# A change to a kernel

A Trainium2 kernel in raw Bass. Each change is traced through the code before it is run; then its result is given, and at the end why.

## The inputs

The reference program's inputs, by name, type and shape:

~~~text
L0_attn_a_hidden_states: float32 [8, 1024, 128]
L0_attn_a_conv_w: float32 [128, 4]
L0_attn_a_Wq: float32 [128, 64]
L0_attn_a_Wk: float32 [128, 64]
L0_attn_a_Wv: float32 [128, 128]
L0_attn_a_Wb: float32 [128, 4]
L0_attn_a_Wg: float32 [128, 128]
L0_attn_a_norm_w: float32 [32]
L0_attn_a_Wo: float32 [128, 128]
L0_attn_b_W_rkv: float32 [128, 384]
L0_attn_b_b_rkv: float32 [384]
L0_attn_b_W_o: float32 [128, 128]
L0_attn_b_b_o: float32 [128]
L0_attn_b_nu_log: float32 [128]
L0_attn_b_gamma_log: float32 [128]
L0_ffn_router_w: float32 [8, 128]
L0_ffn_w_fc: float32 [8, 128, 512]
L0_ffn_b_fc: float32 [8, 512]
L0_ffn_w_proj: float32 [8, 512, 128]
L0_ffn_b_proj: float32 [8, 128]
~~~

## The kernel

This version passes the check below. Parts that the changes do not touch are left out, as marked.

~~~python
from contextlib import ExitStack
import concourse.bass as bass
from concourse import mybir
F32 = mybir.dt.float32
F32R = mybir.dt.float32r
U32 = mybir.dt.uint32
ALU = mybir.AluOpType
ACT = mybir.ActivationFunctionType
AXX = mybir.AxisListType.X
P = 128
D = 128
HEADS = 4
DK = 16
DKP = 32
DV = 32
RH = DV + DK
C = 32
Q = P // C
SUB = 16
# ... lines 20 to 23 left out
def bc(ap, axis, n):
    v = ap.unsqueeze(axis)
    shape = list(v.shape)
    shape[axis] = n
    return v.to_broadcast(shape)
class Chain:
    def __init__(self, eng, sem):
        self.eng, self.sem, self.base, self.k = eng, sem, 0, 0
    def mark(self, ins):
        ins.then_inc(self.sem, 1)
        self.k += 1
        return self.k
    def link(self, ins):
        self.mark(ins)
# ... lines 38 to 46 left out
def hybrid_kernel(nc, ap, out, phases=4):
    assert phases == 4
    B, L, _ = ap["hidden"].shape
    NB = B * L // P
    BPB = L // P
    E, _, HID = ap["w_fc"].shape
# ... lines 53 to 57 left out
    SPARE = E * CAP
# ... lines 59 to 65 left out
    assert GPB == 2 and B == 2 * Q and L == B * P
    CG = BPB // 2
    NCK = L // C
    NPROJ = 2 * HEADS * DK + 2 * HEADS * DV + HEADS
    KW = HEADS * DK
    KQ, V0, G0, B0 = 2 * HEADS * DK, 2 * HEADS * DK, 2 * HEADS * DK + HEADS * DV, NPROJ - HEADS
    ctx = ExitStack()
    with ctx:
# ... lines 74 to 76 left out
        def sb1(name, shape, dt=F32):
            return delta_ctx.enter_context(nc.sbuf_tensor(name, [P] + shape, dt))
        def sem(name):
            return ctx.enter_context(nc.semaphore(name))
        ps = ctx.enter_context(nc.psum_tensor("ps", [P, 8, 512], F32))
# ... lines 82 to 85 left out
        m_p = sb("m_p", [C])
# ... lines 87 to 99 left out
        normw = sb("normw", [DV])
# ... lines 101 to 114 left out
        before = sb("before", [P])
# ... lines 116 to 122 left out
        yT = sb1("yT", [2, 2, Q, 3 + P])
        hT = sb1("hT", [2, Q, P])
        hS = sb1("hS", [CG, 2, Q, C])
        kqv = sb1("kqv", [BPB, G0])
        gs = sb1("gs", [4, BPB, HEADS * DV])
        th = sb1("th", [BPB, HEADS])
        beta = sb1("beta", [BPB, HEADS])
        nbeta = sb1("nbeta", [BPB, HEADS])
        sq = sb1("sq", [BPB, KQ])
        ss = sb1("ss", [BPB, 2 * HEADS])
        rn = sb1("rn", [BPB, 2 * HEADS])
        kn = sb1("kn", [3, BPB, KW])
        qn = sb1("qn", [BPB, KW])
        R = sb1("R", [2, BPB, HEADS, RH])
        kT = sb1("kT", [CG, P])
        qT = sb1("qT", [3, CG, P])
        kqm = sb1("kqm", [CG, 2, 2, P])
        gp = sb1("gp", [3, BPB, HEADS, C])
        n_c = sb1("n_c", [BPB, HEADS, C])
# ... lines 142 to 148 stand in the diff
        wT = sb1("wT", [2, CG, P])
        vp = sb1("vp", [2, 2, HEADS * DV])
        S = sb1("S", [2, Q, 2 * DV])
        oq = sb1("oq", [2, 2, HEADS * DV])
        o = sb1("o", [2, BPB, HEADS * DV])
        osq = sb1("osq", [GB, P])
        ro = sb1("ro", [2, GB * HEADS])
        oT = sb1("oT", [GT])
        def flat(v):
            return v.rearrange("p s t -> p (s t)")
        def diagonal_blocks(t, i, what):
            start, dims = {
                "lm -> ml": (0, [[1, i], [C, i]]),
                "row": (i, [[C, i]]),
                "row out": (C * i, [[1, i]]),
            }[what]
            return bass.AP(tensor=t[:, :, :].tensor, offset=t[:, :, :].offset + start,
                           ap=[list(t[:, :, :].ap[0]), [SUB * C + SUB, 2]] + dims)
# ... lines 167 to 182 left out
        at = sb("at", [2, BPB, E])
# ... lines 184 to 219 left out
        l_const = sb("l_const", [2])
        carry = sb("carry", [B])
        wblob = nc.dram_tensor("wblob", [E, P, WB], F32, kind="Internal").ap()
        xs = nc.dram_tensor("xs", [SPARE + GT, ROW], F32, kind="Internal").ap()
        res = [nc.dram_tensor(f"res{m}", [2 * B * L, D], F32, kind="Internal").ap() for m in range(2)]
        SEMS = {}
        def s(name):
            if name not in SEMS:
                SEMS[name] = sem(name)
            return SEMS[name]
        block = ctx.enter_context(nc.Block())
# ... lines 231 to 239 stand in the diff
        WS0, QS0, KV0 = 0, 2 * DV, 0
        def rows_of(k):
            return slice(C * k, C * k + C)
        N_W = 17
        N_PREP = 2 * E
        def puts(t, p):
            return (t + 1 - p) // 2
        def prep_in(sp, k):
            e, kind = divmod(k, 2)
            if k >= 2:
                sp.wait_ge(s("p_lo"), k - 1)
# ... lines 251 to 254 left out
        def _(sp):
            def load_group(g):
                for r in range(2):
                    for j in range(Q):
                        src = ap["hidden"][Q * r + j, g * P:(g + 1) * P, :].rearrange("(c t) d -> t c d", t=C)
                        sp.dma_start(x_g[rows_of(j), g, :, r, :], src).then_inc(s(f"x_in{g % 2}"), 16)
            load_group(0)
            kw = HEADS * DK
            vw = HEADS * DV
# ... lines 264 to 290 left out
            def moe_sync(m):
# ... lines 292 to 306 left out
                for t in range(m * NT, (m + 1) * NT):
                    b, k = t % XB, t - m * NT
                    row = sp.value_load(tab_u[0:1, 0, k:k + 1], min_val=0, max_val=SPARE)
# ... lines 310 to 313 left out
                    sp.dma_start(xt[:, b], xs[bass.ds(row, GT), :].rearrange("(p j) c -> p j c", j=GB))\
# ... lines 315 to 333 left out
            for b in range(B):
                sp.wait_ge(s("r_took"), B + b + 1)
                for r in range(2):
                    for j in range(Q):
                        dst = out[Q * r + j, b * P:(b + 1) * P, :].rearrange("(c t) d -> t c d", t=C)
                        sp.dma_start(dst, x_g[rows_of(j), b, :, r, :]).then_inc(s("stored"), 16)
            sp.wait_ge(s("stored"), 16 * B * B)
        @block.gpsimd
        def _(pool):
# ... lines 343 to 348 left out
            pool.memset(t_p[:, :, :], 0.0)
# ... lines 350 to 352 left out
            t_diag = t_p[:, :, :]
            pool.affine_select(out=t_diag, in_=t_diag, compare_op=ALU.not_equal, fill=1.0,
                               base=0, pattern=[[1, C], [-1, C]], channel_multiplier=0)
# ... lines 356 to 376 left out
            for q in range(Q):
                r = slice(C * q, C * q + C)
                ins = pool.affine_select(out=m_p[r, :], in_=m_p[r, :], compare_op=ALU.is_ge, fill=0.0,
                                         base=0, pattern=[[1, C]], channel_multiplier=-1)
# ... lines 381 to 386 left out
            def stage_a(g, t):
                if t == A_NORM + 5:
                    pool.wait_ge(s("d_ss"), g + 1)
                    pool.tensor_tensor(rn[:, :, :], ss[:, :, :],
                                       neg_half[:, 0:2 * HEADS * BPB].rearrange("p (n h) -> p n h", n=BPB),
                                       ALU.pow).then_inc(s("d_rn"), 1)
            def post(g, half, t):
                k = t - POST[half]
                if k == 0:
                    gs4 = gs[:, g % 4, half * GB:(half + 1) * GB, :].rearrange("p n (h d) -> p (n h) d", d=DV)
                    pool.wait_ge(s("d_kqv"), (g + 1) * BPB)
                    pool.tensor_tensor(gs4, gs4, bc(normw[:, :], 1, GB * HEADS), ALU.mult).then_inc(s("d_gw"), 1)
                if k == 2:
                    pool.wait_ge(s("d_oss"), g * GPB + half + 1)
                    pool.tensor_tensor(ro[:, half], ro[:, half], neg_half[:, 0:GB * HEADS], ALU.pow)\
# ... lines 402 to 405 left out
            ch.link(pool.tensor_scalar(lam[:, 2:3], lam[:, 2:3], -1.0, None, ALU.mult))
# ... lines 407 to 409 left out
            pool.tensor_scalar(half_br[:, :], b_rkv[:, 0:1], 0.5, None, ALU.mult).then_inc(s("lam_ready"), 1)
# ... lines 411 to 436 left out
            def moe_pool(m):
                def sm(name):
                    return s(f"moe_{name}")
                for t in range(m * NT, (m + 1) * NT):
                    pool.wait_ge(sm("row"), t + 1)
# ... lines 442 to 455 left out
        def _(ve):
# ... lines 457 to 468 left out
            def normalise(n0, nb, rstd_sem, rstd_at, y_sem):
                ve.wait_ge(s(rstd_sem), rstd_at)
                for j in range(nb):
                    ve.tensor_scalar(y[:, j, :], x[:, bass.ds(n0 + j, 1), :].rearrange("p a c -> p (a c)"),
                                     mv[:, j, 0:1], rstd[:, j:j + 1], ALU.subtract, ALU.mult).then_inc(s(y_sem), 1)
            marks = {}
            def stage_l(g, t):
# ... lines 476 to 481 left out
                if 0 <= r < 2:
                    cv = hT[:, r]
                    src = yT[:, g % 2, r, :, k:k + P]
                    if k == 0:
# ... lines 486 to 488 left out
                        marks["conv"] = ch.mark(ve.tensor_scalar(cv, src, conv_w[:, 0:1], None, ALU.mult))
                    else:
                        ch.wait(marks["conv"])
                        ins = ve.scalar_tensor_tensor(cv, src, conv_w[:, k:k + 1], cv, ALU.mult, ALU.add)
                        if k < 3:
                            marks["conv"] = ch.mark(ins)
                        else:
                            ins.then_inc(s("d_conv"), 1)
            def stage_a(g, t):
                for half in range(GPB):
                    hb = slice(half * GB, (half + 1) * GB)
                    if t == A_NORM + 2 + half:
                        ve.wait_ge(s("d_sq"), g * GPB + half + 1)
                        marks["ss"] = ch.mark(ve.tensor_reduce(ss[:, hb], sq[:, hb].rearrange("p n (h d) -> p n h d", d=DK),
                                                               AXX, ALU.add))
                if t == A_NORM + 4:
                    ch.wait(marks["ss"])
                    ve.tensor_scalar(ss[:, :, :], ss[:, :, :], NORM_MIN_SQ, None, ALU.max).then_inc(s("d_ss"), 1)
                for k, (dst, c0, h0) in enumerate(((kn[:, g % 3], 0, 0), (qn[:, :, :], KW, HEADS))):
                    if t == A_KN + k:
                        ve.wait_ge(s("d_rn"), g + 1)
                        ve.tensor_tensor(dst.rearrange("p n (h d) -> p n h d", d=DK),
                                         kqv[:, :, c0:c0 + KW].rearrange("p n (h d) -> p n h d", d=DK),
                                         bc(rn[:, :, h0:h0 + HEADS], 3, DK), ALU.mult).then_inc(s("d_kn"), 1)
                if t == A_R:
                    ve.tensor_scalar(beta[:, :, :], th[:, :, :], 0.5, 0.5, ALU.mult, ALU.add)
                    marks["beta"] = ch.mark(ve.tensor_scalar(nbeta[:, :, :], th[:, :, :], -0.5, -0.5, ALU.mult, ALU.add))
                for half in range(GPB):
                    hb = slice(half * GB, (half + 1) * GB)
                    if t == A_R + 1 + half:
                        ch.wait(marks["beta"])
                        if g >= 2:
                            ve.wait_ge(s("d_uwp"), (g - 1) * CG)
                        ve.tensor_tensor(R[:, g % 2, hb, :, 0:DV],
                                         kqv[:, hb, V0:V0 + HEADS * DV].rearrange("p n (h d) -> p n h d", d=DV),
                                         bc(beta[:, hb, :], 3, DV), ALU.mult)
                if t == A_R + 3:
                    ve.wait_ge(s("d_kn"), 2 * g + 1)
                    ve.tensor_tensor(R[:, g % 2, :, :, DV:RH], kn[:, g % 3].rearrange("p n (h d) -> p n h d", d=DK),
                                     bc(beta[:, :, :], 3, DK), ALU.mult).then_inc(s("d_R"), 1)
                c, odd = divmod(t - A_GRAM, 2)
                if 0 <= c < CG and not odd:
                    ve.wait_ge(s("d_gram"), g * CG + c + 1)
                    both = slice(2 * c, 2 * c + 2)
                    grams = ps[:, 0:4, 0:P].rearrange("p b (h z t) -> p b h z t", h=2, z=2)
                    ve.tensor_tensor(n_c[:, both].rearrange("p n (a h) t -> p (n a) h t", h=2), grams[:, :, :, 0],
                                     bc(nbeta[:, both].rearrange("p n (a h) -> p (n a) h", h=2), 3, C), ALU.mult)
                    ve.tensor_tensor(gp[:, g % 3, both].rearrange("p n (a h) t -> p (n a) h t", h=2), grams[:, :, :, 1],
                                     bc(bc(m_p[:, :], 1, 2), 1, 4), ALU.mult).then_inc(s("d_gp"), 1)
            def row_of_inverse(g, t, step):
                i = t - B_INV + 1
# ... lines 540 to 571 stand in the diff
                    at = g * CG + c
                    both = slice(2 * c, 2 * c + 2)
                    def by_pair(v):
                        return v.rearrange("p n (a d) -> p (n a) d", d=2 * DV)
                    if k == 1:
                        ve.wait_ge(s("d_ws"), at + 1)
                        ve.wait_ge(s("d_uw"), at + 1)
                        ve.tensor_tensor(by_pair(vp[:, at % 2]), by_pair(u[:, g % 2, both]), ps[:, 0:4, WS0:WS0 + 2 * DV],
                                         ALU.subtract).then_inc(s("d_vp"), 1)
                    if k == 3 and at + 1 < NCK:
                        ve.wait_ge(s("d_kv"), at + 1)
                        for h in range(2):
                            cols = slice(DV * h, DV * h + DV)
                            ins = ve.scalar_tensor_tensor(S[:, (at + 1) % 2, :, cols], ps[:, 0:4, KV0 + DV * h:KV0 + DV * h + DV],
                                                          head_of[:, h, 0:1], S[:, at % 2, :, cols], ALU.mult, ALU.add)
                        ins.then_inc(s("d_S"), 1)
                    if k == 5:
                        ve.wait_ge(s("d_pv"), at + 1)
                        ve.wait_ge(s("d_oq"), at + 1)
                        ve.tensor_tensor(o[:, g % 2, both], oq[:, at % 2],
                                         ps[:, BK_O, 0:2 * P].rearrange("p (n d) -> p n d", n=2), ALU.add)\
                            .then_inc(s("d_o"), 1)
            def post(g, half, t):
                k = t - POST[half]
                blocks = slice(half * GB, (half + 1) * GB)
                gs4 = gs[:, g % 4, blocks, :]
                o4 = o[:, g % 2, blocks, :]
                if k == 1:
                    ve.wait_ge(s("d_osq"), g * GPB + half + 1)
                    ch.link(ve.tensor_reduce(ro[:, half], osq[:, :, :].rearrange("p n (h d) -> p (n h) d", d=DV),
                                             AXX, ALU.add))
                    ve.tensor_scalar(ro[:, half], ro[:, half], 1.0 / DV, RMS_EPS, ALU.mult, ALU.add)\
                        .then_inc(s("d_oss"), 1)
                if k == 3:
                    ve.wait_ge(s("d_gw"), g * GPB + half + 1)
                    marks["gs"] = ch.mark(ve.tensor_tensor(gs4, gs4, o4, ALU.mult))
                if k == 5:
                    ch.wait(marks["gs"])
                    ve.wait_ge(s("d_ro"), g * GPB + half + 1)
                    ve.tensor_tensor(o4.rearrange("p n (h d) -> p (n h) d", d=DV),
                                     gs4.rearrange("p n (h d) -> p (n h) d", d=DV),
                                     bc(ro[:, half], 2, DV), ALU.mult).then_inc(s("d_og"), 1)
                if k == 8:
                    ve.wait_ge(s("d_out"), g * GPB + half + 1)
                    xg = x[:, g * BPB + half * GB:g * BPB + (half + 1) * GB, :]
                    ve.tensor_tensor(xg, xg, ps[:, BK_P, :].rearrange("p (n c) -> p n c", n=GB), ALU.add)\
                        .then_inc(s("d_x"), 1)
            def prep_low(i, t):
                k, left = divmod(t - 2, 5)
                if i in (-2, -1) and left == 0 and 0 <= k < E:
                    k += (i + 2) * E
                    ve.wait_ge(s("p_hi"), k + 1)
                    ve.tensor_tensor(hl[:, 1, :], raw[:, k % 2, :], hl[:, 0, :].bitcast(F32), ALU.subtract)\
                        .then_inc(s("p_lo"), 1)
            ve.wait_ge(s("consts"), 1)
            by_head = ident[:, :].rearrange("p (a h d) -> p h a d", h=2, d=DK)
# ... lines 628 to 633 stand in the diff
                    prep_low(i, t)
                    inverse, state = 0 <= i + 1 < B, 0 <= i < B
                    if inverse:
                        row_of_inverse(i + 1, t, 0)
                    if state:
                        stage_c(i, t)
                    if inverse:
                        row_of_inverse(i + 1, t, 1)
                    if 0 <= i - 1 < B:
                        post(i - 1, 1, t)
                    if state:
                        post(i, 0, t)
                    if inverse:
                        stage_b(i + 1, t)
# ... lines 648 to 651 left out
            def route_vector(m):
                def sm(name):
                    return s(f"moe_{name}")
                def normal(g):
# ... lines 656 to 658 left out
                    for j in range(BPB):
                        ve.tensor_scalar(ysc[:, g % 2, j, 0:D], x[:, g % B * BPB + j, :], mv[:, j, 0:1], rstd[:, j:j + 1],
                                         ALU.subtract, ALU.mult).then_inc(sm("y"), 1)
                def choose(g):
# ... lines 663 to 669 left out
                    k = ch.mark(ins)
# ... lines 671 to 673 left out
                    for k in range(2):
                        ins = ve.tensor_tensor(oh[:, k], bc(iota8[:, :], 1, BPB), bc(idxf[:, :, k], 2, E), ALU.is_equal)
                    ch.link(ins)
                    ve.tensor_tensor(hit[:, :, :], oh[:, 0], oh[:, 1], ALU.add).then_inc(sm("hit"), 1)
                def weigh(g):
                    ve.wait_ge(sm("tanh"), g + 1)
                    ve.tensor_scalar(w12[:, 0, :], tnh[:, :], -0.5, 0.5, ALU.mult, ALU.add)
                    ch.link(ve.tensor_scalar(w12[:, 1, :], tnh[:, :], 0.5, 0.5, ALU.mult, ALU.add))
                    for k in range(2):
                        ins = ve.tensor_tensor(ohw[:, k], oh[:, k], bc(w12[:, k, :], 2, E), ALU.mult)
                    ch.link(ins)
                    ch.mark(ve.tensor_tensor(ysc[:, g % 2, :, D:D + E], ohw[:, 0], ohw[:, 1], ALU.add))
                    ch.mark(ve.scalar_tensor_tensor(ysc[:, g % 2, :, TO:TO + E], oh[:, 1], float(B * L),
                                                    bc(ids[:, g % B * BPB:(g % B + 1) * BPB], 2, E), ALU.mult, ALU.add))
                def place(g):
# ... lines 689 to 693 left out
                    ch.link(ve.tensor_tensor_scan(run[:, g % 2].rearrange("p e n -> p (e n)"),
                                                  restart[:, :, :].rearrange("p e n -> p (e n)"),
                                                  tot[:, :, :].rearrange("p e n -> p (e n)"), 0.0, ALU.mult, ALU.add))
# ... lines 697 to 699 left out
                    ch.link(ve.tensor_tensor(at[:, :, :, :], oh[:, :, :, :],
                                             bc(pos[:, :, :].rearrange("p e n -> p n e"), 1, 2), ALU.mult))
                    ch.link(ve.tensor_reduce(slot[:, :, :], at[:, :, :, :], AXX, ALU.add))
# ... lines 703 to 705 left out
                def table():
# ... lines 707 to 709 left out
                    ch.link(ve.tensor_tensor(over[:, :, :], bc(steps[:, :], 1, E), bc(n_e[:, :], 2, B * L // GT), ALU.is_lt))
                    ch.link(ve.tensor_reduce(t_e[:, :], over[:, :, :], AXX, ALU.add))
                    ch.link(ve.tensor_tensor_scan(t_end[:, :], ones_row[:, 0:E], t_e[:, :], 0.0, ALU.mult, ALU.add))
                    ch.link(ve.tensor_tensor(t_at[:, :], t_end[:, :], t_e[:, :], ALU.subtract))
                    ve.tensor_tensor(in_e[:, :, :], bc(tiles[:, :], 2, E), bc(t_at[:, :], 1, NT + 1), ALU.is_ge)
                    ve.tensor_tensor(in_f[:, :, :], bc(tiles[:, :], 2, E), bc(t_end[:, :], 1, NT + 1), ALU.is_ge)
                    ch.link(ve.scalar_tensor_tensor(row0[:, :], t_at[:, :], float(-GT), first[:, :], ALU.mult, ALU.add))
                    ch.link(ve.tensor_tensor(in_e[:, :, :], in_e[:, :, :], in_f[:, :, :], ALU.subtract))
                    ch.link(ve.tensor_tensor(in_f[:, :, :], in_e[:, :, :], bc(iota8[:, :], 1, NT + 1), ALU.mult))
                    ch.link(ve.tensor_reduce(tab[:, 1], in_f[:, :, :], AXX, ALU.add))
                    ch.link(ve.tensor_scalar(row0[:, :], row0[:, :], float(-SPARE), None, ALU.add))
                    ch.link(ve.scalar_tensor_tensor(in_f[:, :, :], bc(tiles[:, :], 2, E), float(GT), bc(row0[:, :], 1, NT + 1),
                                                    ALU.mult, ALU.add))
                    ch.link(ve.tensor_tensor(in_f[:, :, :], in_f[:, :, :], in_e[:, :, :], ALU.mult))
                    ch.link(ve.tensor_reduce(tab[:, 0], in_f[:, :, :], AXX, ALU.add))
# ... lines 725 to 735 left out
            def moe_vector(m):
# ... lines 737 to 744 left out
                def weights(t):
# ... lines 746 to 750 left out
                    own = bc(bc(wb[:, b, OH:OH + E].bitcast(F32), 1, 2), 1, GB)
                    ch.link(ve.tensor_tensor(wsel[:, :, :, :], xt[:, b, :, D:ROW].rearrange("p j (z e) -> p j z e", z=2),
                                             own, ALU.mult))
                    ch.link(ve.tensor_reduce(wts[:, t % IR], wsel[:, :, :, :], AXX, ALU.add))
# ... lines 755 to 763 left out
                def rows(t):
# ... lines 765 to 767 left out
                    ve.tensor_tensor(orow[:, t % 2], ps[:, 6, :].rearrange("p (j c) -> p j c", j=GB),
                                     bc(wts[:, t % IR, :, 0], 2, D), ALU.mult).then_inc(sm("row"), 1)
# ... lines 770 to 772 left out
                for t in range(t0, t1 + 2):
# ... lines 774 to 776 left out
                    for c in range(HC):
                        if t < t1:
                            hidden_low(t, c)
                        if c == 1 and t >= t0 + 2:
                            rows(t - 2)
# ... lines 782 to 791 left out
            def linrec_vector():
# ... lines 793 to 798 left out
                def batch(b, p, first=False, last=False):
                    for half in range(GPB):
                        ve.wait_ge(s("l_k"), b * GPB + half + 1)
                        here = slice(Q * half, Q * half + Q)
                        ins = ve.scalar_tensor_tensor(l_kv[:, here, 1:1 + P],
                                                      ps[:, 4 + 3 * half, :].rearrange("p (q t) -> p q t", t=P),
                                                      b_rkv[:, 2:3], l_k[p][:, here, 1:1 + P], ALU.add, ALU.mult)
                        ins.then_inc(s("l_kv"), 1)
                    ve.wait_ge(s("l_kv"), (b + 1) * GPB)
                    ch.mark(ve.tensor_tensor_scan(flat(l_u1), flat(l_dec), flat(l_kv), 0.0, ALU.mult, ALU.add))
                    ch.mark(ve.tensor_tensor_scan(flat(l_u2), flat(l_dec), flat(l_k[p]), 0.0, ALU.mult, ALU.add))
# ... lines 810 to 815 left out
                    if not last:
                        ch.mark(ve.tensor_copy(l_k[1 - p][:, :, 0:1], l_u2[:, :, P:P + 1]))
                    ch.mark(ve.tensor_copy(carry[:, :], l_u1[:, :, P]))
                    ch.wait()
                    ve.scalar_tensor_tensor(flat(l_u2), flat(l_k[p]), lam[:, 1:2], flat(l_u2), ALU.mult, ALU.add)\
                        .then_inc(s("l_den"), 1)
                    ch.link(ve.scalar_tensor_tensor(flat(l_u1), flat(l_kv), lam[:, 1:2], flat(l_u1), ALU.mult, ALU.add))
                    ch.mark(ve.tensor_copy(l_kv[:, :, 0], carry[:, :]))
# ... lines 824 to 827 left out
                    ch.link(ve.tensor_tensor(flat(l_u1), flat(l_u1), flat(l_u2), ALU.mult))
# ... lines 829 to 831 left out
                    ve.tensor_tensor(l_x.rearrange("p (c q t) -> p c q t", c=CG, t=C),
                                     l_u1[:, :, 1:1 + P].rearrange("p q (c t) -> p c q t", t=C),
                                     l_r[p].rearrange("p (q c t) -> p c q t", c=CG, t=C), ALU.mult).then_inc(s("l_xT"), 1)
# ... lines 835 to 838 left out
                ch.link(ve.tensor_copy(l_dec[:, :, 1:1 + P], lam[:, 0:1].unsqueeze(2).to_broadcast([P, B, P])))
# ... lines 840 to 853 left out
        def _(act):
# ... lines 855 to 866 left out
            def stage_l(g, t):
                for r in range(2):
                    if t == L_T + r:
                        act.wait_ge(s("d_T"), g * GPB + r + 1)
                        tile = ps[:, BK_A, :].rearrange("p (c j t) -> p c j t", c=CG, j=Q)
                        if g + 1 < B:
                            if g >= 1:
                                act.wait_ge(s("d_conv"), (g - 1) * GPB + r + 1)
                            act.copy(yT[:, (g + 1) % 2, r, :, 0:3], tile[:, CG - 1, :, C - 3:C])
                        if g >= 2:
                            act.wait_ge(s("d_conv"), (g - 2) * GPB + r + 1)
                        act.copy(yT[:, g % 2, r, :, 3:3 + P].rearrange("p j (c t) -> p c j t", t=C), tile)\
                            .then_inc(s("d_yT"), 1)
                    if t == L_CONV + 4 * r + 4:
                        act.wait_ge(s("d_conv"), g * GPB + r + 1)
                        act.wait_ge(s("d_proj"), g * BPB)
                        act.activation(hS[:, :, r].rearrange("p c j t -> p j c t"),
                                       hT[:, r].rearrange("p j (c t) -> p j c t", t=C), ACT.Silu).then_inc(s("d_h"), 1)
            def stage_a(g, t):
                n = t - A_PROJ
                if 0 <= n < BPB:
# ... lines 888 to 892 left out
                    bank = (BK_A, BK_B)[n % 2]
                    act.copy(kqv[:, n, :], ps[:, bank, 0:G0])
                    act.activation(th[:, n, :], ps[:, bank, B0:NPROJ], ACT.Tanh, scale=0.5)
                    act.activation(gs[:, g % 4, n, :], ps[:, bank, G0:B0], ACT.Silu).then_inc(s("d_kqv"), 1)
                half = t - (A_NORM + 1)
                if 0 <= half < GPB:
                    hb = slice(half * GB, (half + 1) * GB)
                    act.wait_ge(s("d_kqv"), g * BPB + (half + 1) * GB)
                    act.wait_ge(s("d_ss"), g)
                    act.activation(sq[:, hb], kqv[:, hb, 0:KQ], ACT.Square).then_inc(s("d_sq"), 1)
                for z in range(2):
                    if t == A_KQT + 1 + 2 * z:
# ... lines 905 to 909 left out
                        if z == 0:
                            act.copy(kT[:, :, :], turned)
                        else:
                            if g >= 3:
                                act.wait_ge(s("d_o"), (g - 2) * CG)
                            act.copy(qT[:, g % 3], turned)
# ... lines 916 to 918 left out
            def applied(g, c):
                act.wait_ge(s("d_uwp"), g * CG + c + 1)
                if g >= 2:
                    act.wait_ge(s("d_vp"), (g - 2) * CG + c + 1)
                if g * CG + c >= 2:
                    act.wait_ge(s("d_wT"), g * CG + c - 1)
                uw = ps[:, BK_B, 0:2 * HEADS * RH].rearrange("p (n h d) -> p n h d", n=2, h=HEADS)
                act.copy(wk[:, c % 2].rearrange("p n (h d) -> p n h d", h=HEADS), uw[:, :, :, DV:RH])
                act.copy(u[:, g % 2, 2 * c:2 * c + 2].rearrange("p n (h d) -> p n h d", h=HEADS), uw[:, :, :, 0:DV])\
                    .then_inc(s("d_uw"), 1)
            def turned_w(g, c):
                act.wait_ge(s("d_wT"), g * CG + c + 1)
                act.copy(wT[:, g % 2, c, :], ps[:, BK_O, 0:P]).then_inc(s("d_wTs"), 1)
            def stage_c(g, t):
                c, k = divmod(t, C_STEP)
                if c < CG and k == 1:
                    at = g * CG + c
                    act.wait_ge(s("d_vp"), at + 1)
                    if at >= 2:
# ... lines 938 to 949 stand in the diff
                    act.wait_ge(s("d_o"), g * CG + 2 * half + 2)
                    act.wait_ge(s("d_oss"), g * GPB + half)
                    act.activation(osq[:, :, :], o[:, g % 2, half * GB:(half + 1) * GB, :], ACT.Square).then_inc(s("d_osq"), 1)
                if k == 6:
                    act.wait_ge(s("d_oT"), g * GPB + half + 1)
                    act.copy(oT[:, :], ps[:, BK_P, :]).then_inc(s("d_oTs"), 1)
            def prep_high(i, t):
                k, left = divmod(t - 2, 5)
                if i in (-2, -1) and left == 0 and 0 <= k < E:
                    k += (i + 2) * E
                    act.wait_ge(s(f"p_in{k % 2}"), 16 * (k // 2 + 1))
                    if k >= 1:
                        act.wait_ge(s("p_out"), 16 * k)
                    act.copy(hl[:, 0, :], raw[:, k % 2, :]).then_inc(s("p_hi"), 1)
            for i in range(-3, B + 1):
                for t in range(SLOTS):
                    prep_high(i, t)
                    if 0 <= i < B:
                        stage_c(i, t)
                    if 0 <= i - 1 < B:
# ... lines 970 to 978 stand in the diff
                        stage_l(i + 3, t)
                    if i == -3 and t == L_T + GPB:
                        act.wait_ge(s("setup_T"), 1)
                        act.copy(routerT[:, :], ps[:, 0, 0:E])
                        act.wait_ge(s("fillers"), 1)
                        act.copy(cst[:, :, 0:HC], ps[:, 0, 128:128 + E * HC].rearrange("p (e c) -> p e c", e=E))
                        act.copy(cst[:, :, HC], ps[:, 0, 256:256 + E]).then_inc(s("setup_sb"), 1)
            def route_scalar(m):
                def sm(name):
                    return s(f"moe_{name}")
                for g in range(m * B, (m + 1) * B):
                    for half in range(GPB):
                        act.wait_ge(sm("yT"), g * GPB + half + 1)
                        act.copy(yTf[:, half * GT:(half + 1) * GT], ps[:, half, :]).then_inc(sm("yf"), 1)
                    act.wait_ge(sm("dlt"), g + 1)
                    act.activation(tnh[:, :], dlt[:, :], ACT.Tanh, scale=0.5).then_inc(sm("tanh"), 1)
            def moe_scalar(m):
                def sm(name):
                    return s(f"moe_{name}")
                def tokens_high(t):
# ... lines 999 to 1001 left out
                    act.copy(yTh[:, t % 2, :], ps[:, 4, :]).then_inc(sm("yh"), 1)
# ... lines 1003 to 1031 left out
            def linrec_scalar():
                def batch(b, p):
                    for half in range(GPB):
                        act.wait_ge(s("l_T"), b * GPB + half + 1)
                        act.copy(l_yT[:, half * GT:(half + 1) * GT].rearrange("p (j c t) -> p c j t", j=Q, t=C),
                                 ps[:, half, :].rearrange("p (c j t) -> p c j t", c=CG, t=C)).then_inc(s("l_yT"), 1)
                    for half in range(GPB):
                        hs = slice(half * GT, half * GT + GT)
# ... lines 1040 to 1042 left out
                        act.activation(l_k[p][:, Q * half:Q * half + Q, 1:1 + P],
# ... lines 1044 to 1060 left out
        def _(pe):
            pe.wait_ge(s("consts"), 1)
            def stage_l(g, t):
                r = t - L_T
                if 0 <= r < 2:
                    for c in range(CG):
                        n = 2 * c + r
                        pe.wait_ge(s("d_y"), g * BPB + n + 1)
                        pe.wait_ge(s("d_yT"), g * GPB + r)
                        pe.wait_ge(s("d_kqv"), g * BPB)
                        ins = pe.transpose(ps[:, BK_A, c * P:(c + 1) * P], y[:, n, :], ident[:, :])
                    ins.then_inc(s("d_T"), 1)
            def stage_a(g, t):
                n = t - A_PROJ
                if 0 <= n < BPB:
                    pe.wait_ge(s("d_h"), g * GPB + n % 2 + 1)
                    bank = (BK_A, BK_B)[n % 2]
                    if n >= 2:
# ... lines 1079 to 1086 stand in the diff
                    if t == A_KQT + 2 * z:
                        src = (kn[:, g % 3], qn[:, :, :])[z]
                        pe.wait_ge(s("d_kn"), 2 * g + z + 1)
                        pe.wait_ge(s("d_yT"), min(g + 2, B) * GPB)
                        pe.wait_ge(s("d_kqTs"), 2 * g + z)
                        for c in range(CG):
                            ins = pe.transpose(ps[:, BK_A, c * P:(c + 1) * P],
                                               src[:, 2 * c:2 * c + 2, :].rearrange("p n d -> p (n d)"), ident[:, :])
                        ins.then_inc(s("d_kqT"), 1)
                c, odd = divmod(t - A_GRAM, 2)
                if 0 <= c < CG and not odd:
                    pe.wait_ge(s("d_kqTs"), 2 * g + 2)
                    pe.wait_ge(s("d_gp"), g * CG + c)
                    if g >= 2 and c == 0:
                        pe.wait_ge(s("d_S"), (g - 1) * CG + 1)
                    for j in range(Q):
                        for a in range(4):
                            ins = pe.matmul(ps[rows_of(j), a, 0:P], kT[rows_of(a), c, rows_of(j)],
# ... lines 1105 to 1119 stand in the diff
                                for q in range(Q):
                                    ins = pe.matmul(ps[rows_of(q), BK_B, k0:k0 + RH], t_c[rows_of(q), 2 * c + n, h, :],
# ... lines 1122 to 1131 stand in the diff
                c, k = divmod(t, C_STEP)
                if c >= CG:
                    return
                at = g * CG + c
                if k == 0:
                    pe.wait_ge(s("d_S"), at + 1)
                    pe.wait_ge(s("d_wTs"), at + 1)
                    pe.wait_ge(s("d_oq"), at)
                    pe.wait_ge(s("d_gp"), min(g + 2, B) * CG)
                    for left, col0 in ((wT[:, g % 2, c, :], WS0), (qT[:, g % 3, c, :], QS0)):
                        for j in range(Q):
                            for a in range(4):
                                ins = pe.matmul(ps[rows_of(j), a, col0:col0 + 2 * DV], left[rows_of(a), rows_of(j)],
                                                S[rows_of(a), at % 2, j, :], start=True, stop=True, skip_group_check=True)
                    ins.then_inc(s("d_ws"), 1)
# ... lines 1147 to 1162 stand in the diff
                                cols = slice(2 * DK * (a % 2), 2 * DK * (a % 2) + 2 * DK)
                                vals = slice(2 * DV * (a % 2), 2 * DV * (a % 2) + 2 * DV)
                                ins = pe.matmul(ps[rows_of(a), j, KV0:KV0 + 2 * DV], kn[rows_of(j), g % 3, 2 * c + a // 2, cols],
# ... lines 1166 to 1171 stand in the diff
                    pe.wait_ge(s("d_og"), g * GPB + half + 1)
                    pe.wait_ge(s("d_x"), g * GPB + half)
                    for j in range(GB):
                        ins = pe.transpose(ps[:, BK_P, j * P:(j + 1) * P], o[:, g % 2, half * GB + j, :], ident[:, :])
                    ins.then_inc(s("d_oT"), 1)
                if k == 7:
                    pe.wait_ge(s("d_oTs"), g * GPB + half + 1)
                    for j in range(GB):
                        ins = pe.matmul(ps[:, BK_P, j * P:(j + 1) * P], oT[:, j * P:(j + 1) * P], wo[:, :],
                                        start=True, stop=True)
                    ins.then_inc(s("d_out"), 1)
            for i in range(-3, B + 1):
                for t in range(SLOTS):
                    if 0 <= i < B:
                        stage_c(i, t)
                    if 0 <= i - 1 < B:
# ... lines 1188 to 1196 stand in the diff
                        stage_l(i + 3, t)
                    if i == -3 and t == L_T + GPB:
                        pe.wait_ge(s("w_in"), 16 * N_W)
                        pe.transpose(ps[:, 0, 0:E], router[0:E, :], ident[0:E, 0:E])
                        pe.transpose(ps[:, 0, 128:128 + E * HC], bfc_rows[0:E * HC, :], ident[0:E * HC, 0:E * HC])
                        pe.transpose(ps[:, 0, 256:256 + E], bpr_rows[0:E, :], ident[0:E, 0:E])\
                            .then_inc(s("setup_T"), 1)
                        pe.wait_ge(s("setup_sb"), 1)
            def route_tensor(m):
                def sm(name):
                    return s(f"moe_{name}")
                for g in range(m * B, (m + 1) * B):
# ... lines 1209 to 1230 left out
            def moe_tensor(m):
# ... lines 1232 to 1240 left out
                def up(t):
# ... lines 1242 to 1244 left out
                    for c in range(HC):
# ... lines 1246 to 1248 left out
                        low = wb[:, b, HID + c * P:HID + (c + 1) * P]
                        pe.matmul(ps[:, c, :], high, yTh[:, t % 2, :], start=True, stop=False)
                        pe.matmul(ps[:, c, :], high, yTl[:, t % 2, :], start=False, stop=False)
                        pe.matmul(ps[:, c, :], low, yTh[:, t % 2, :], start=False, stop=True).then_inc(sm("fc"), 1)
                def down(t):
# ... lines 1254 to 1256 left out
                    for c in range(HC):
                        pe.wait_ge(sm("lo"), t * HC + c + 1)
                        high = wb[:, b, 2 * HID + c * P:2 * HID + (c + 1) * P]
                        low = wb[:, b, 3 * HID + c * P:3 * HID + (c + 1) * P]
                        pe.matmul(ps[:, 5, :], high, hidh[:, t % 2, c, :], start=(c == 0), stop=False)
                        pe.matmul(ps[:, 5, :], high, hidl[:, t % 2, c, :], start=False, stop=False)
                        ins = pe.matmul(ps[:, 5, :], low, hidh[:, t % 2, c, :], start=False, stop=(c == HC - 1))
                    ins.then_inc(sm("dn"), 1)
                def back(t):
                    pe.wait_ge(sm("oT"), t + 1)
                    if t >= 1:
                        pe.wait_ge(sm("row"), t)
# ... lines 1269 to 1284 left out
            def linrec_tensor():
# ... lines 1286 to 1302 left out
                def project(b, ahead):
                    pe.wait_ge(s("l_xT"), b + 2)
                    for half in range(GPB):
                        if ahead:
                            pe.wait_ge(s("l_yT"), (b + 1) * GPB + half + 1)
                        for j in range(GB):
                            n = half * GB + j
                            cols = slice(j * D, (j + 1) * D)
# ... lines 1311 to 1345 left out
~~~

## The check

Each version is built for the chip and then run in the instruction-level simulator with its race detector on. The run must end, and the outputs must be finite and agree with the reference within bounds. A version can fail by a data race, a semaphore race, a deadlock, NaN or inf, wrong values, a read of memory that it has not written, or a refusal by the build. The simulator fills memory that was never written with NaN and refuses most reads of bytes that still belong to an earlier tile. The race detector takes semaphore waits and drains, with what follows from them, as order. Queue order serves between TensorE's matmuls and transposes, except in the row-tile case below; on another engine it does not order a compute instruction's write after an earlier compute instruction's read, whatever the distance. It also counts as data races, when nothing orders them, two engines on one PSUM bank and 32-partition quadrant, reads included; two matmuls from different row tiles of one tiling mode into one bank and quadrant; and two Pool instructions in which different Q7 cores both read or both write the same 16 partitions, the cores being counted from each operand's start partition. A wait on an engine's compute instruction covers its earlier compute instructions. Most reads of SBUF or PSUM bytes last written under another tensor's name are refused, padding included.

## Change 1, to the kernel above

~~~diff
--- before.py
+++ after.py
@@ -142,7 +142,8 @@
         n_p = sb1("n_p", [C, C])
         t_p = sb1("t_p", [C, C])
         prod = sb1("prod", [2, SUB, SUB])
-        prod2 = sb1("prod2", [SUB, C])
+        x_n = sb1("x_n", [BPB, HEADS, C])
+        nx = sb1("nx", [BPB, HEADS, SUB])
         t_c = sb1("t_c", [BPB, HEADS, C])
         u = sb1("u", [2, BPB, HEADS * DV])
         wk = sb1("wk", [2, 2, KW])
@@ -231,9 +232,9 @@
         x_g = x[:, :, :].rearrange("p (g c r) d -> p g c r d", c=CG, r=2)
         L_VAR, L_RSTD, L_Y, L_T, L_CONV = 1, 2, 4, 9, 32
         A_PROJ, A_NORM, A_KN, A_R, A_KQT, A_GRAM = 0, 8, 20, 22, 26, 33
-        B_INV, B_TC = 1, 32
+        B_INV, B_TC, B_NX, B_MERGE = 1, 17, 19, 21
         C_STEP = 10
-        UW = ((34, 37), (9, 13))
+        UW = (24, 27, 30, 33)
         POST = (17, 1)
         SLOTS = 42
         BK_O, BK_P, BK_B, BK_A = 4, 5, 6, 7
@@ -540,32 +541,32 @@
                 if t == 0 and step == 0:
                     ve.wait_ge(s("d_gp"), (g + 1) * CG)
                     ve.transpose(n_p[:, :, :], n_c[:, :, :, :].rearrange("p n h j -> p j (n h)")).then_inc(s("d_np"), 1)
-                if 1 <= i < C and step == 0:
+                if 1 <= i < SUB and step == 0:
                     if i == 1:
                         ve.wait_ge(s("d_np"), g + 1)
                     else:
                         ch.wait(marks["row"])
-                    if i < SUB:
-                        ins = ve.tensor_tensor(prod[:, :, 0:i, 0:i], diagonal_blocks(t_p, i, "lm -> ml"),
-                                               bc(diagonal_blocks(n_p, i, "row"), 2, i), ALU.mult)
-                    else:
-                        t_ml = t_p[:, 0:i, 0:SUB].rearrange("p l m -> p m l")
-                        n_row = n_p[:, 0:i, i:i + 1].rearrange("p l a -> p a l").to_broadcast([P, SUB, i])
-                        ins = ve.tensor_tensor(prod2[:, :, 0:i], t_ml, n_row, ALU.mult)
+                    ins = ve.tensor_tensor(prod[:, :, 0:i, 0:i], diagonal_blocks(t_p, i, "lm -> ml"),
+                                           bc(diagonal_blocks(n_p, i, "row"), 2, i), ALU.mult)
                     marks["prod"] = ch.mark(ins)
-                if 1 <= i < C and step == 1:
+                if 1 <= i < SUB and step == 1:
                     ch.wait(marks["prod"])
-                    if i < SUB:
-                        ins = ve.tensor_reduce(diagonal_blocks(t_p, i, "row out"), prod[:, :, 0:i, 0:i], AXX, ALU.add)
-                    else:
-                        ins = ve.tensor_reduce(t_p[:, i, 0:SUB], prod2[:, :, 0:i], AXX, ALU.add)
-                    marks["row"] = ch.mark(ins)
+                    marks["row"] = ch.mark(ve.tensor_reduce(diagonal_blocks(t_p, i, "row out"), prod[:, :, 0:i, 0:i],
+                                                            AXX, ALU.add))
             def stage_b(g, t):
                 if t == B_TC:
                     ch.wait(marks["row"])
                     if g >= 1:
                         ve.wait_ge(s("d_uwp"), g * CG)
                     ve.transpose(t_c[:, :, :, :].rearrange("p n h i -> p i (n h)"), t_p[:, :, :]).then_inc(s("d_inv"), 1)
+                if t == B_TC + 1:
+                    ve.transpose(x_n[:, :, :, 0:SUB].rearrange("p n h x -> p x (n h)"),
+                                 t_p[:, :, 0:SUB].rearrange("p i x -> p x i")).then_inc(s("d_xn"), 1)
+                if t == B_MERGE:
+                    ve.wait_ge(s("d_xnx"), g + 1)
+                    low = t_c[:, :, :, SUB:C].rearrange("p n h x -> p (n h) x")
+                    ve.tensor_tensor(low, low, ps[:, BK_B, :].rearrange("p (k x) -> p k x", x=SUB), ALU.add)\
+                        .then_inc(s("d_tc"), 1)
             def stage_c(g, t):
                 c, k = divmod(t, C_STEP)
                 if c < CG:
@@ -628,6 +629,7 @@
             for h in range(2):
                 ch.link(ve.tensor_reduce(mcol[:, h, :], by_head[:, h], AXX, ALU.add))
                 ve.tensor_reduce(head_of[:, h, 0:1], mcol[:, h, :], AXX, ALU.add).then_inc(s("masks"), 1)
+            ve.memset(x_n[:, :, :, SUB:C], 0.0)
             ve.memset(S[:, 0], 0.0).then_inc(s("d_S"), 1)
             for i in range(-3, B + 1):
                 for t in range(SLOTS):
@@ -938,12 +940,15 @@
                         act.wait_ge(s("d_o"), at - 1)
                     act.copy(oq[:, at % 2].rearrange("p n (a d) -> p (n a) d", d=2 * DV), ps[:, 0:4, QS0:QS0 + 2 * DV])\
                         .then_inc(s("d_oq"), 1)
-            def apply(g, late, t):
-                for k in range(2):
-                    if t == UW[late][k]:
-                        applied(g, 2 * late + k)
-                    if t == UW[late][k] + 2:
-                        turned_w(g, 2 * late + k)
+            def stage_b(g, t):
+                if t == B_NX:
+                    act.wait_ge(s("d_nxp"), g + 1)
+                    act.copy(nx[:, :, :, :].rearrange("p n h x -> p (n h x)"), ps[:, BK_B, :]).then_inc(s("d_nx"), 1)
+                for c in range(CG):
+                    if t == UW[c]:
+                        applied(g, c)
+                    if t == UW[c] + 2:
+                        turned_w(g, c)
             def post(g, half, t):
                 k = t - POST[half]
                 if k == 0:
@@ -970,9 +975,8 @@
                         post(i - 1, 1, t)
                     if 0 <= i < B:
                         post(i, 0, t)
-                        apply(i, 1, t)
                     if 0 <= i + 1 < B:
-                        apply(i + 1, 0, t)
+                        stage_b(i + 1, t)
                     if 0 <= i + 2 < B:
                         stage_a(i + 2, t)
                     if 0 <= i + 3 < B:
@@ -1079,8 +1083,8 @@
                         pe.wait_ge(s("d_kqv"), g * BPB + n - 1)
                     if n == 0:
                         pe.wait_ge(s("d_kqTs"), 2 * g)
-                    if n == 1 and g >= 2:
-                        pe.wait_ge(s("d_uw"), (g - 2) * CG + 2)
+                    if n == 1 and g >= 1:
+                        pe.wait_ge(s("d_uw"), (g - 1) * CG)
                     pe.matmul(ps[:, bank, 0:NPROJ], hS[:, n // 2, n % 2].rearrange("p j t -> p (j t)"), w_all[:, :],
                               start=True, stop=True).then_inc(s("d_proj"), 1)
                 for z in range(2):
@@ -1105,15 +1109,31 @@
                                             kqm[rows_of(a), c, :, :, rows_of(j)], start=True, stop=True,
                                             skip_group_check=True)
                     ins.then_inc(s("d_gram"), 1)
-            def apply(g, late, t):
-                for k in range(2):
-                    c = 2 * late + k
+            def stage_b(g, t):
+                def each_block(left, right, rows):
+                    for n in range(BPB):
+                        for h in range(HEADS):
+                            k0 = (n * HEADS + h) * SUB
+                            for q in range(Q):
+                                r = slice(C * q, C * q + rows)
+                                ins = pe.matmul(ps[rows_of(q), BK_B, k0:k0 + SUB], left[r, n, h, 0:C], right(r, n, h),
+                                                start=True, stop=True, skip_group_check=True)
+                    return ins
+                if t == B_NX:
+                    pe.wait_ge(s("d_inv"), g + 1)
+                    pe.wait_ge(s("d_kqv"), min(g + 2, B) * BPB)
+                    pe.wait_ge(s("d_uw"), g * CG)
+                    each_block(n_c, lambda r, n, h: t_c[r, n, h, SUB:C], C).then_inc(s("d_nxp"), 1)
+                if t == B_MERGE:
+                    pe.wait_ge(s("d_xn"), g + 1)
+                    pe.wait_ge(s("d_nx"), g + 1)
+                    each_block(x_n, lambda r, n, h: nx[r, n, h, :], SUB).then_inc(s("d_xnx"), 1)
+                for c in range(CG):
                     at = g * CG + c
-                    if t == UW[late][k]:
+                    if t == UW[c]:
                         pe.wait_ge(s("d_R"), g + 1)
-                        pe.wait_ge(s("d_inv"), g + 1)
+                        pe.wait_ge(s("d_tc"), g + 1)
                         pe.wait_ge(s("d_uw"), at)
-                        pe.wait_ge(s("d_kqv"), min(g + 2 + late, B) * BPB)
                         for n in range(2):
                             for h in range(HEADS):
                                 k0 = (n * HEADS + h) * RH
@@ -1122,10 +1142,10 @@
                                                     R[rows_of(q), g % 2, 2 * c + n, h, :], start=True, stop=True,
                                                     skip_group_check=True)
                         ins.then_inc(s("d_uwp"), 1)
-                    if t == UW[late][k] + 2:
+                    if t == UW[c] + 2:
                         pe.wait_ge(s("d_uw"), at + 1)
                         pe.wait_ge(s("d_wTs"), at)
-                        pe.wait_ge(s("d_o"), g * CG + max(c - 1, 0))
+                        pe.wait_ge(s("d_o"), (g - 1) * CG + (3, 3, 3, 4)[c] if g >= 1 else 0)
                         pe.transpose(ps[:, BK_O, 0:P], wk[:, c % 2].rearrange("p n d -> p (n d)"), ident[:, :])\
                             .then_inc(s("d_wT"), 1)
             def stage_c(g, t):
@@ -1147,16 +1167,6 @@
                 if k == 2:
                     pe.wait_ge(s("d_vp"), at + 1)
                     pe.wait_ge(s("d_oq"), at + 1)
-                    pe.wait_ge(s("d_o"), at)
-                    pe.wait_ge(s("d_wTs"), g * CG + min(c + 2, CG))
-                    for n in range(2):
-                        for h in range(HEADS):
-                            k0 = n * P + h * DV
-                            for j in range(Q):
-                                ins = pe.matmul(ps[rows_of(j), BK_O, k0:k0 + DV], gp[rows_of(j), g % 3, 2 * c + n, h, :],
-                                                vp[rows_of(j), at % 2, n, h * DV:h * DV + DV], start=True, stop=True,
-                                                skip_group_check=True)
-                    ins.then_inc(s("d_pv"), 1)
                     if at + 1 < NCK:
                         for a in range(4):
                             for j in range(Q):
@@ -1166,6 +1176,16 @@
                                                 vp[rows_of(j), at % 2, a // 2, vals], start=True, stop=True,
                                                 skip_group_check=True)
                         ins.then_inc(s("d_kv"), 1)
+                    pe.wait_ge(s("d_o"), at)
+                    pe.wait_ge(s("d_wTs"), min(g + 1 + (c == 3), B) * CG - (c == 3 and g + 1 < B))
+                    for n in range(2):
+                        for h in range(HEADS):
+                            k0 = n * P + h * DV
+                            for j in range(Q):
+                                ins = pe.matmul(ps[rows_of(j), BK_O, k0:k0 + DV], gp[rows_of(j), g % 3, 2 * c + n, h, :],
+                                                vp[rows_of(j), at % 2, n, h * DV:h * DV + DV], start=True, stop=True,
+                                                skip_group_check=True)
+                    ins.then_inc(s("d_pv"), 1)
             def post(g, half, t):
                 k = t - POST[half]
                 if k == 6:
@@ -1188,9 +1208,8 @@
                         post(i - 1, 1, t)
                     if 0 <= i < B:
                         post(i, 0, t)
-                        apply(i, 1, t)
                     if 0 <= i + 1 < B:
-                        apply(i + 1, 0, t)
+                        stage_b(i + 1, t)
                     if 0 <= i + 2 < B:
                         stage_a(i + 2, t)
                     if 0 <= i + 3 < B:
~~~

### Trace

1. The hunks, in order.
- Buffers: `prod2` (2048 B per partition) goes, `x_n` [8,4,32] (4096 B) and `nx` [8,4,16] (2048 B) come. Growth is 4096 B, and the total cannot be formed from the printed lines.
- Constants: `B_TC` 32 to 17, `B_NX` = 19, `B_MERGE` = 21, `UW = (24, 27, 30, 33)`.
- VectorE `row_of_inverse`: only rows 1..15 of both diagonal blocks. `stage_b` gains a transpose into `x_n` (`d_xn`) and a merge into `t_c` from bank 6 (`d_xnx`, `d_tc`).
- VectorE memset of `x_n[..., SUB:C]`.
- ScalarE: `apply` becomes `stage_b`, with a copy from bank 6 into `nx` (`d_nx`), then `applied` and `turned_w` for four c. The calls move to `stage_b(i + 1, t)`.
- TensorE projection: n == 1 waits `d_uw` at (g-1)*CG.
- TensorE `stage_b`: two sets of block matmuls into bank 6, all UW matmuls, and the wT transposes into bank 4 with a new `d_o` wait.
- TensorE `stage_c`: the pv matmuls move behind kv, still under `if k == 2:`, with a new `d_wTs` wait.
- TensorE loop: `stage_b(i + 1, t)` stands after `stage_c(i, t)`.

2. Sizes. P = 128, C = 32, so Q = 4, B = 8, BPB = 8, CG = 4, GPB = 2, GB = 4, NCK = 32. Each block set writes 32 blocks of 16 columns, which is 512 fp32 and exactly one 2 KiB bank.

3. Is the new algebra right? `t_c[x, n, h, i]` holds T[i,x]; `n_c[l, n, h, a]` holds N[l,a]. The first set gives sum over l of N[l,a]·T[16+x,l]. The block T[16.., 0..15] is zero in `t_p`, since the rows that filled it are no longer computed, so this is (T22·N)[x,a]. The second set takes only partitions a < 16, so it multiplies by T11 held in `x_n[a, ..., i']`. The result is T21[16+x, i'] for i' < 16, and 0 for i' >= 16 because of the memset. The merge adds it to `t_c[..., 16:32]`. The values are those of the block inverse.

4. Are the operands legal? Each matmul takes lhsT and rhs from quadrant q and writes quadrant q, so no two row tiles share a bank and quadrant. K = 16 starts at 32q. The merge has one PSUM input and one SBUF input, both starting at partition 0. The copy into `nx` is ScalarE reading PSUM into SBUF. All fit the PSUM access table in the Trainium skill's PSUM page.

5. Is `x_n` written before TensorE reads it? The memset and the transpose are earlier VectorE instructions than, or the one behind, `d_xn`, and `pe.wait_ge(s("d_xn"), g + 1)` covers both. Rewriting it for group g+1 comes after the VectorE merge of g, which waited `d_xnx` at g+1. Both directions are ordered.

6. `n_c` has one buffer and a new reader at i = g-1, t = 19. The next writer is VectorE `stage_a` for group g+1 at i = g-1, t = 33. Between them VectorE executes `ve.wait_ge(s("d_xnx"), g + 1)` at t = 21, on a later TensorE instruction than the reads. That orders it.

7. Merge: it reads `t_c` that VectorE itself wrote at t = 17. The path is `d_inv`, TensorE's NX wait, then `d_xnx` back to VectorE, so the same-engine dependency has a semaphore path. The next rows written into `t_p` come after both transposes by the same return path.

8. Bank 6 over one iteration i:
- t = 1,3,5,7: projection of group i+2, read by ScalarE under `d_kqv`.
- t = 19: NX of group g = i+1 waits `d_kqv` at min(g+2, B)*8, which covers that projection, and `d_uw` at g*4.
- t = 21: waits `d_nx`, so ScalarE's read is over.
- t = 24: UW waits `d_tc`, so VectorE's read is over; the later ones wait `d_uw` at `at`.
- Next iteration, n == 1: `d_uw` at (g-1)*4 covers the group whose UW ran in the previous iteration.
Every change of owner has a wait.

9. Bank 4 (`BK_O`). Its writers are pv at t = 2, 12, 22, 32 (k == 2 of c = 0..3) and the wT transposes at `UW[c] + 2` = 26, 29, 32, 35. VectorE reads o at t = 5, 15, 25, 35. Two writers fall on slot t = 32: pv of c = 3 and the transpose of c = 2. Which comes first on TensorE? The loop calls `stage_c(i, t)` ahead of `stage_b(i + 1, t)`, so pv of c = 3 is first.

10. What does that pv wait for? `pe.wait_ge(s("d_wTs"), min(g + 1 + (c == 3), B) * CG - (c == 3 and g + 1 < B))`.
- g = 0, c = 0: min(1,8)*4 - 0 = 4, group 0's own, made at i = -1. c = 1 and c = 2 ask the same 4.
- g = 0, c = 3: min(2,8)*4 - 1 = 7.
- middle trip g = 3, c = 3: 5*4 - 1 = 19.
- last g = 7, c = 3: min(9,8)*4 - 0 = 32, all made by then.

11. Who can bring `d_wTs` to 7 at g = 0? The printed increment is in `turned_w`: `act.wait_ge(s("d_wT"), g * CG + c + 1)` then a copy `.then_inc(s("d_wTs"), 1)`. It follows TensorE's transposes one for one. Before i = 0, t = 32, TensorE has issued:
- i = -1: group 0, c = 0..3, four transposes.
- i = 0, t = 26: group 1, c = 0, the fifth.
- i = 0, t = 29: group 1, c = 1, the sixth.
The seventh is group 1, c = 2, at `UW[2] + 2` = 30 + 2 = 32, called from `stage_b(1, 32)`, which stands after `stage_c(0, 32)` in TensorE's stream.

12. So `d_wT` stops at 6, ScalarE's `turned_w(1, 2)` waits for `d_wT` >= 7, `d_wTs` stops at 6, and TensorE waits for 7 ahead of the transpose that would supply it. Is the wait perhaps in another slot? The pv lines are indented under `if k == 2:`, and `divmod(32, 10)` is (3, 2). Could the queue pull the transpose forward? The Trainium skill's TensorE page allows only weight loads to go ahead of in-flight matmuls; matmuls stay in program order, and the transpose sits behind a semaphore wait of the same stream. The cycle does not depend on timing.

13. Does the run reach that wait? At i = 0 the transpose at t = 26 needs `d_o` at 3, which VectorE gives at t = 25 after the pv of c = 2. kv of c = 3 issues before the blocked wait and is unaffected. The wait `d_o` at `at` = 3 is met as well. Only `d_wTs` remains.

14. Weighing. The inverse, the new buffers and bank 6 hold together. The `(3, 3, 3, 4)` waits and the `- 1` assume that the c = 2 transpose precedes the last pv, while the slot order places it behind. TensorE is expected to stop at group 0, c = 3, on every schedule, and the other engines then stop on what it would have produced. No race or unwritten read was found before that point. The forecast is a deadlock.

Verdict before the run: it deadlocks (chance of passing: 3 in 100).

### Result

The version deadlocked.

~~~text
DeadlockException: Deadlock detected!
simulate(): machine quiescent with 57 timeline(s) still parked — deadlock:
  core 0 I-10973: parked on SemWait { wait: SyncWait { sync_type: semaphore, id: 210, ant_name: Some("d_wT"), wait_mode: sem_ge_imm, wait_value: Some(7), wait_reg: None }, receive_overhead_ns: 8 }
  core 0 I-15074: parked on SemWait { wait: SyncWait { sync_type: semaphore, id: 211, ant_name: Some("d_wTs"), wait_mode: sem_ge_imm, wait_value: Some(7), wait_reg: None }, receive_overhead_ns: 29 }
  core 0 I-199: parked on SemWait { wait: SyncWait { sync_type: semaphore, id: 111, ant_name: Some("moe_ends"), wait_mode: sem_ge_imm, wait_value: Some(1), wait_reg: None }, receive_overhead_ns: 0 }
[cut]
~~~

## Trying a fix

Steps 11 and 12 found it. The message's I-15074 is parked on `d_wTs` at 7 and I-10973 on `d_wT` at 7, the seventh transpose, set by `UW[2] + 2` = 32. The repair must issue that transpose ahead of slot 32; the rest is cut.

~~~diff
--- before.py
+++ after.py
@@ -235,5 +235,5 @@
         B_INV, B_TC, B_NX, B_MERGE = 1, 17, 19, 21
         C_STEP = 10
-        UW = (24, 27, 30, 33)
+        UW = (24, 27, 29, 33)
         POST = (17, 1)
         SLOTS = 42
~~~

The third transpose moves to slot 31, and ScalarE's copy with it, so `d_wTs` can reach 7 before the last pv. Its `d_o` count of 3 comes from VectorE's slot 25; the fourth transpose stays at 35. Slot 29 now holds the second transpose and the third UW set, whose `d_uw` comes from ScalarE's slot 27. The bank waits are unchanged. A race hidden behind the deadlock, or the left-out lines, remain the risk. Chance of passing: 88 in 100.

The patched version passed the check.

The pass confirms that the seventh transpose is now issued ahead of the wait for 7, so that ScalarE's copy can meet it, and that no other fault shows in the simulator; the patched version was not run on a chip. The try asked for more than the fault does when it said that the transpose must go ahead of slot 32: with every wait and count kept, it has to stand ahead of the last pv in TensorE's stream, which an earlier place within slot 32 would also give. The patch cures the fault: every wait and count is kept, as is the block inverse. The order of bank 4 changes, since the c = 2 transpose now takes the bank before the last pv, which is the order that the counts assume. It gives up only spacing, since the second transpose and the third UW set now share slot 29.

## Why change 1 failed

A wait can be met only if none of the increments that it needs stands behind it in the same engine's stream, or depends, even through another engine, on an instruction that does. Here ScalarE makes the increment, but it waits for a transpose behind TensorE's wait. Before the change the late transposes stood at t = 11 and 15, ahead of the pv at 12 and 22 that counted them. The Trainium skill's TensorE page keeps matmuls in program order, and its hang page names unsatisfiable waits, so a chip would hang too (not run).

The trace in hindsight. Steps 9 to 12 decided it, and they hold: slot 32 holds both the last pv and the c = 2 transpose, and the call order puts pv first. The passing run agrees with steps 3 to 7 about the block inverse and its buffers, as far as the simulator goes. Step 8's bank 6 order was traced at the old `UW` slots; the patched version moves the third set from 30 to 29, under the same waits. Step 1 left the space total open because of left-out lines; the build went through.

To carry over. When a change moves work between slots of a software-pipelined loop, count, for each wait, the increments that can be made without any instruction behind it on the same in-order queue, following them through the other engines. Where a wait and the instruction that its count rests on fall in one slot, use the call order to decide which is first.
